# A change to a kernel

A Trainium2 kernel in raw Bass. Each change is traced through the code before it is run; then its result is given, and at the end why.

## The inputs

From the reference program:

~~~python
kernel_name = 'mk_cond_seq_d2_seqx_r2_dc1fb7'
~~~

The reference program's inputs, by name, type and shape:

~~~text
x: float32 [8, 512, 512]
condB_vol: float32 [8]
itok_B_34_63: int32 [8]
fside_Bx16xSxS_0: float32 [8, 16, 512, 512]
mask_Bx1xSxS_bk0: bool [8, 1, 512, 512]
L0_cond_w1: float32 [512, 2048]
L0_cond_b1: float32 [2048]
L0_cond_w2: float32 [2048, 512]
L0_cond_b2: float32 [512]
L0_cond_pd_w: float32 [512, 4]
L0_cond_pd_b: float32 [4]
L0_cond_vqc_w: float32 [2, 4, 3]
L0_cond_pu_w: float32 [4, 512]
L0_cond_pu_b: float32 [512]
L0_cond_q_scale: float32 [1]
L0_cond_ln_g: float32 [512]
L0_cond_ln_b: float32 [512]
L1_cond_W_ada: float32 [512, 1024]
L1_cond_b_ada: float32 [1024]
L1_cond_Wq: float32 [512, 512]
L1_cond_bq: float32 [512]
L1_cond_Wk: float32 [512, 512]
L1_cond_bk: float32 [512]
L1_cond_Wv: float32 [512, 512]
L1_cond_bv: float32 [512]
L1_cond_Wo: float32 [512, 512]
L1_cond_bo: float32 [512]
L1_cond_W1: float32 [512, 2048]
L1_cond_b1: float32 [2048]
L1_cond_W2: float32 [2048, 512]
L1_cond_b2: float32 [512]
L1_cond_g2: float32 [512]
L1_cond_beta2: float32 [512]
~~~

## The kernel

This version passes the check below. Parts that the changes do not touch are left out, as marked.

~~~python
from contextlib import ExitStack
import numpy as np
import concourse.bass as bass
from concourse import mybir
F32 = mybir.dt.float32
F32R = mybir.dt.float32r
BF16 = mybir.dt.bfloat16
U8 = mybir.dt.uint8
I32 = mybir.dt.int32
ALU = mybir.AluOpType
ACT = mybir.ActivationFunctionType
AX = mybir.AxisListType
P = 128
B, S, D, F, H = 8, 512, 512, 2048, 16
HD = D // H
KT = D // P
TT = S // P
FT = F // P
WIRES, LAYERS = 4, 2
# ... lines 20 to 29 left out
Q_SCALE = float(HD) ** -0.5
# ... lines 31 to 38 left out
def wait_apart(eng, passed, *waits):
    for sem, value in waits:
        eng.wait_ge(sem, value)
    eng.sem_inc(passed, 1)
class Chain:
    def __init__(self, eng, sem):
        self.eng, self.sem, self.base, self.n = eng, sem, 0, 0
    def at(self, base):
        self.base, self.n = base, 0
    def step(self, ins):
        self.n += 1
        ins.then_inc(self.sem, 1)
# ... lines 51 to 55 left out
class Setup:
    LOADS = 11
    def __init__(self, nc, ctx, take, keep, t, consts, scratch, banks, w_pass, ada_row, ampt, prob):
        sb = lambda n, s, d=F32: take(f"su_{n}", s, d)
        sem = lambda n: ctx.enter_context(nc.semaphore(f"su_{n}"))
# ... lines 61 to 76 left out
        self.s_in, self.ident_in, self.wada_in, self.bada_in, self.chain, self.reduced, self.sines, self.sigmoid, \
            self.silu, self.gates_set, self.circuit_mm, self.circuit_set, self.ada_mm, self.ada_rows, self.stored = map(sem, (
# ... lines 79 to 82 left out
    def load(self, sp):
# ... lines 84 to 96 left out
        sp.dma_start(self.ada.rearrange("p a n -> p (a n)"), t["L1_cond_b_ada"].partition_broadcast(B)).then_inc(self.bada_in, 16)
    def load_wada(self, sp, half):
        if half == 1:
            sp.wait_ge(self.ada_mm, 1)
# ... lines 101 to 116 left out
    def choices(self, dve, link):
# ... lines 118 to 122 left out
        link(nc.vector.tensor_scalar(keep.q_factor[:, :], keep.take_q[:, :], self.qs[:, 0:1], None, ALU.mult))
    def embedding_angles(self, dve, link):
        nc = self.nc
        link(nc.vector.tensor_copy(self.steps[:, :], self.steps_i[:, :]))
        link(nc.vector.tensor_scalar(self.steps[:, :], self.steps[:, :], 4000.0 / 100.0, None, ALU.mult))
        for k in range(KT):
            link.step(nc.vector.tensor_scalar(self.ang[:, k, :], self.steps[:, :], self.freq[:, k % 2:k % 2 + 1], None, ALU.mult))
# ... lines 130 to 132 left out
    def circuit_phases(self, dve, link):
        nc, vang = self.nc, self.vang
        n = LAYERS * WIRES * DIM
        theta = self.vw[:, :].rearrange("p (g a) -> p g a", a=3)[:, :, 1:2].to_broadcast([DIM, LAYERS * WIRES, DIM])
        link.step(nc.vector.tensor_scalar(vang[:, 0:n].rearrange("p (g b) -> p g b", b=DIM), theta, 0.5, None, ALU.mult))
        for c in range(2):
            link(nc.vector.tensor_tensor(self.vprod[:, c, :], self.vcoef[:, c, :], self.vw[:, :], ALU.mult))
        for c in range(2):
            for d in range(2):
                link(nc.vector.tensor_reduce(vang[:, n + 2 * c + d:n + 2 * c + d + 1], self.vprod[:, c, :], AX.X, ALU.add))
        self.reduce_angle(link, vang[:, :], self.voff[:, :], self.vturn[:, :]).then_inc(self.reduced, 1)
    def gate_products(self, dve, link):
        nc = self.nc
        n = LAYERS * WIRES * DIM
        dve.wait_ge(self.sines, 2)
        g = self.vsin[:, 0:n].rearrange("p (l u v b) -> p l u v b", l=LAYERS, u=2, v=2)
        for l in range(LAYERS):
            link(nc.vector.tensor_tensor(self.pair[:, l, :, :], g[:, l, :, 0, :], g[:, l, :, 1, :], ALU.mult))
        link(nc.vector.tensor_tensor(self.gates[:, :, :], self.pair[:, :, 0, :], self.pair[:, :, 1, :], ALU.mult))
        for c in range(2):
            nc.vector.tensor_scalar(self.rot2[:, c, :], self.gates[:, 1, :], self.vsin[:, n + 1 - c:n + 2 - c], None, ALU.mult)\
                .then_inc(self.gates_set, 1)
    def embedding_silu(self, dve):
        dve.wait_ge(self.sigmoid, 1)
        self.nc.vector.tensor_tensor(self.sig[:, :, :], self.sig[:, :, :], self.sine[:, :, :], ALU.mult).then_inc(self.silu, 1)
    def circuit_out(self, dve, link):
        nc, keep, part = self.nc, self.keep, self.part
        n = LAYERS * WIRES * DIM
# ... lines 161 to 163 left out
        link.step(nc.vector.tensor_scalar(part[:, 0, :], im, sin_b, None, ALU.mult))
        link(nc.vector.tensor_scalar(part[:, 1, :], im, cos_b, None, ALU.mult))
        for i in range(3):
            for column, phase, op in ((0, cos_b, ALU.subtract), (1, sin_b, ALU.add)):
                nc.vector.scalar_tensor_tensor(keep.circuit[:, i, column * DIM:(column + 1) * DIM], re, phase, part[:, column, :],
                                               ALU.mult, op).then_inc(self.circuit_set, 1)
# ... lines 170 to 173 left out
    def ada_out(self, dve, link, half):
        nc, ada = self.nc, self.ada
        dve.wait_ge(self.bada_in, 16)
        dve.wait_ge(self.ada_mm, half + 1)
        bank = self.banks[1 - half][0:B, :]
        if half == 0:
            link(nc.vector.tensor_tensor(ada[:, 0, :], bank, ada[:, 0, :], ALU.add))
            nc.vector.tensor_scalar(ada[:, 0, :], ada[:, 0, :], 1.0, None, ALU.add).then_inc(self.ada_rows, 1)
        else:
            nc.vector.tensor_tensor(ada[:, 1, :], bank, ada[:, 1, :], ALU.add).then_inc(self.ada_rows, 1)
# ... lines 184 to 191 left out
    def circuit_products(self, pe, p_out):
        nc = self.nc
        pe.wait_ge(self.gates_set, 2)
        pe.wait_ge(p_out, 1)
# ... lines 196 to 199 left out
    def ada_product(self, pe, half):
        pe.wait_ge(self.silu, 1)
        pe.wait_ge(self.wada_in, 16 * half + 16)
        for k in range(KT):
            mm = self.nc.tensor.matmul(self.banks[1 - half][0:B, :], self.sig[:, k, :], self.wada[:, k, :],
                                       start=k == 0, stop=k == KT - 1)
        mm.then_inc(self.ada_mm, 1)
# ... lines 207 to 213 left out
KB = 1024
# ... lines 215 to 217 left out
    def at(self, start, name, shape, dtype=F32):
        with ExitStack() as ctx:
            if start:
                ctx.enter_context(self.nc.sbuf_tensor(f"before_{name}", [P, start], U8))
            return ctx.enter_context(self.nc.sbuf_tensor(name, shape, dtype))
    def run(self, start, end):
        here = [start]
        def take(name, shape, dtype=F32):
# ... lines 226 to 232 left out
XTH, XTL, XRES = 128 * KB, 136 * KB, 144 * KB
XIN, W_PASS, ROWS = 152 * KB, 160 * KB, 168 * KB
HIDDEN, STACK = 176 * KB, 188 * KB
ROW, PUB_ROW, PD, PT = 192 * KB, 196 * KB, 198 * KB, 200 * KB
SETUP, SMALL, COLUMNS = 202 * KB, 204 * KB, 204 * KB + 832
def ffn_stage(nc, ctx, mem, banks, small, keep, t, table, scratch, l0, out):
# ... lines 239 to 243 left out
    at = lambda start, n, s, d=F32: mem.at(start, f"{L}_{n}", s, d)
    sem = lambda n: ctx.enter_context(nc.semaphore(f"{L}_{n}"))
    w1h, w1l = at(W1H, "w1h", [P, FT // TT, KT, TT * P], F32R), at(W1L, "w1l", [P, FT // TT, KT, TT * P], F32R)
    w2h, w2l = at(W2H, "w2h", [P, FT, D], F32R), at(W2L, "w2l", [P, FT, D], F32R)
    xin, xres, w_pass = at(XIN, "xin", [P, TT, D]), at(XRES, "xres", [P, TT, D]), at(W_PASS, "w_pass", [P, TT, D])
# ... lines 249 to 252 left out
    row, b2r = at(ROW, "row", [P, D]), at(ROW + 2 * KB, "b2r", [P, D])
    gain, offset = at(ROWS, "gain", [P, D]), at(ROWS + 2 * KB, "offset", [P, D])
    b1c = small("L0_b1c", [P, FT]) if l0 else at(COLUMNS, "b1c", [P, FT])
    stat, mv, power, rstd, shift = keep.stat, keep.mv, keep.power, keep.rstd, keep.shift
    turn, acc, misc = banks[0:2], banks[2:6], banks[6:8]
    first_turn = banks[0:4]
    consts_in, w_hi, w_lo = map(sem, ("consts_in", "w_hi", "w_lo"))
    x_in, xres_in, stored = map(sem, ("x_in", "xres_in", "stored"))
    turned, xt_hi, xt_lo = map(sem, ("turned", "xt_hi", "xt_lo"))
    h_mm, h_act, h_hi, h_lo, y_mm, y_out = map(sem, ("h_mm", "h_act", "h_hi", "h_lo", "y_mm", "y_out"))
    row_added, n_var, n_rstd, n_shift, normed = map(sem, ("row_added", "n_var", "n_rstd", "n_shift", "normed"))
    gained, affine_done, dve_chain = map(sem, ("gained", "affine_done", "dve_chain"))
    passed_dve, passed_pe = sem("passed_dve"), sem("passed_pe")
    if l0:
        pub_row = at(PUB_ROW, "pub_row", [P, D])
# ... lines 268 to 273 stand in the diff
        stack = at(STACK + 2 * KB, "stack", [6 * DIM, S], F32R)
        pdw, pdb = at(COLUMNS, "pdw", [P, KT, WIRES]), small("L0_pdb", [P, WIRES])
        angle, cos_sin = keep.angle, keep.cos_sin
        take = mem.run(SETUP, SMALL)
# ... lines 278 to 286 stand in the diff
        gain0, offset0 = at(XTL, "gain0", [P, D]), at(XTL + 2 * KB, "offset0", [P, D])
        xin0 = at(W2H + 24 * KB, "xin0", [P, TT, D])
    across = lambda n: t[n].partition_broadcast(P)
    g, o = across("L0_cond_ln_g" if l0 else "L1_cond_g2"), across("L0_cond_ln_b" if l0 else "L1_cond_beta2")
    columns = (b1c[:, :], b1.rearrange("(m p) -> p m", p=P))
    wide = [(b2r[:, :], b2.partition_broadcast(P)), (gain[:, :], g), (offset[:, :], o)]
    if l0:
        urgent = [columns]
        behind = (pdw[:, :, :], t["L0_cond_pd_w"].rearrange("(k p) n -> p k n", p=P))
# ... lines 296 to 313 left out
    if not l0:
        passed = [at((W2H, HIDDEN + 8 * KB, W2H + 8 * KB)[c], f"passing{c}", [P, TT, D]) for c in range(EARLY)]
        passing = passed + [(xres, w_pass)[c % 2] for c in range(EARLY, CH)]
    x_count = lambda b: (b - AHEAD) * KT
    if l0:
# ... lines 319 to 321 left out
        ring = [at((W_PASS, XRES)[i // TT] + i % TT * 2 * KB, f"ring{i}", [P, KT, P]) for i in range(2 * TT)]
        ring_in = [sem(f"ring_in{i}") for i in range(2 * TT)]
        x0_in = [sem(f"x0_in{k}") for k in range(KT)]
        urgent_in, pdw_in = map(sem, ("urgent_in", "pdw_in"))
# ... lines 326 to 336 left out
    def on_sync(sp):
# ... lines 338 to 340 left out
            else:
                sp.wait_ge(y_out, b * TT + n)
        def store(b):
            wait_tiles(b, TT)
            sp.dma_start(rows(out[b]), xres[:, :, :]).then_inc(stored, 16)
# ... lines 346 to 351 stand in the diff
            if l0 and last:
                ahead()
            if not first:
                store(b - 1)
                sp.wait_ge(stored, b * 16)
            else:
                sp.wait_ge(w_lo, len(pieces) if l0 else CH)
            sp.dma_start(xres[:, :, :], rows(x_src[b])).then_inc(xres_in, 16)
            if l0 and first:
                setup.load_wada(sp, 1)
                setup.store_rows(sp)
# ... lines 363 to 368 stand in the diff
            def load_piece(n):
                sp.dma_start(piece(n)[3], piece(n)[0]).then_inc(ring_in[n % len(ring)], 16)
            setup.load_ident(sp)
            for k in range(KT):
                cut = slice(k * P, (k + 1) * P)
                sp.dma_start(xin[:, :, cut], rows(x_src[0])[:, :, cut]).then_inc(x0_in[k], 16)
# ... lines 375 to 380 left out
            sp.dma_start(*behind).then_inc(pdw_in, 16)
            setup.load(sp)
# ... lines 383 to 389 left out
            setup.load_wada(sp, 0)
            each_batch(sp, body)
        def early(part):
            if part == 0:
                sp.dma_start(xin0[:, :, :], rows(x_src[0])).then_inc(x_in, 16)
            elif part == 1:
# ... lines 396 to 419 left out
    def on_gpsimd(pool):
# ... lines 421 to 423 left out
        def norm_tile(buf, n, i, g, o):
            pool.wait_ge(normed, n * TT + i + 1)
            nc.gpsimd.tensor_tensor(buf[:, i, :], buf[:, i, :], g, ALU.mult).then_inc(gained, 1)
            pool.wait_ge(gained, n * TT + i + 1)
            nc.gpsimd.tensor_tensor(buf[:, i, :], buf[:, i, :], o, ALU.add).then_inc(affine_done, 1)
# ... lines 429 to 436 left out
        def body(b, first, last):
            if l0 and not first:
                tail(b - 1)
            if not l0 and not last:
                norm(xin, b + 1, gain[:, :], offset[:, :])
# ... lines 442 to 444 left out
            for i in range(TT):
                nc.gpsimd.tensor_tensor(xres[:, i, :], xres[:, i, :], (row if l0 else b2r)[:, :], ALU.add)\
# ... lines 447 to 469 left out
    def on_scalar(act):
# ... lines 471 to 493 left out
            for k in range(KT):
                turn_out_of(b, k)
        def run(beside=None):
            def body(b, first, last):
# ... lines 498 to 505 stand in the diff
                        act.wait_ge(h_lo, b * FT + m - 1)
                    if l0 and first and m == 0:
                        act.wait_ge(urgent_in, 16 * len(urgent))
                    nc.scalar.activation(hid[m % 2][:, :], turn[m % 2][:, :], func, bias=b1c[:, m:m + 1]).then_inc(h_act, 1)
                    if l0 and first and m == 1:
                        inputs()
# ... lines 512 to 516 left out
                    if l0 and first and m == 4:
                        setup.take_sines(act)
                    if l0 and first and m == 5:
                        setup.take_sigmoid(act)
# ... lines 521 to 523 left out
                        norm(xres, 2 * b - 1)
                    if l0 and m == 5:
                        act.wait_ge(p_out, b + 1)
                        nc.scalar.activation(angle[:, :, :], angle[:, :, :], ACT.Sigmoid).then_inc(p_sig, 1)
                    if l0 and m == 6:
# ... lines 529 to 535 stand in the diff
                        nc.scalar.activation(stack[:, :], misc[1][0:6 * DIM, :], ACT.Square).then_inc(prob_hi, 1)
                        nc.scalar.activation(prob, misc[1][2 * DIM:4 * DIM, :], ACT.Square).then_inc(prob_hi, 1)
                    if not l0 and not last and m == 8:
                        norm(xin, b + 1)
                    if l0 and last:
# ... lines 541 to 543 left out
            if l0:
                act.wait_ge(setup.ident_in, 16)
# ... lines 546 to 555 left out
    def on_vector(dve):
        link = Chain(dve, dve_chain)
        setup_link = Chain(dve, setup.chain) if l0 else None
        def split(c, k):
            _, hi, lo = chunks[c]
            dve.wait_ge(w_hi, KT * c + k + 1)
            ins = nc.vector.tensor_tensor(lo[:, k, :], passing[c][:, k, :], hi[:, k, :].bitcast(F32), ALU.subtract)
            if k == KT - 1:
                ins.then_inc(w_lo, 1)
# ... lines 565 to 577 left out
        def norm_mean(n):
# ... lines 579 to 582 left out
            nc.vector.tensor_scalar(mv[:, :, 1], mv[:, :, 1], EPS, None, ALU.add).then_inc(n_var, 1)
        def norm_shift(n):
            dve.wait_ge(n_rstd, n + 1)
            nc.vector.scalar_tensor_tensor(shift[:, :], mv[:, :, 0], -1.0, rstd[:, :], ALU.mult, ALU.mult)\
# ... lines 587 to 592 left out
            for k in range(KT):
                turn_out_of(b, k)
        def circuit_row(b, first):
            if not first:
                dve.wait_ge(row_added, b * TT)
# ... lines 598 to 607 stand in the diff
        def circuit_angles(b):
            dve.wait_ge(p_sig, b + 1)
            link(nc.vector.tensor_scalar(cos_sin[:, 1, :, :], angle[:, :, :], PI, 0.5, ALU.mult, ALU.mult))
            nc.vector.tensor_scalar(cos_sin[:, 0, :, :], cos_sin[:, 1, :, :], -1.0, PI / 2, ALU.mult, ALU.add)\
                .then_inc(halved, 1)
        def circuit_amplitudes(b):
            dve.wait_ge(cs_out, b + 1)
            for h in range(2):
                for i in range(2):
                    one = cos_sin[:, i, :, 2 * h:2 * h + 1].to_broadcast([P, TT, 2])
                    two = cos_sin[:, :, :, 2 * h + 1].rearrange("p c t -> p t c")
                    link(nc.vector.tensor_tensor(pairs[:, h, :, 2 * i:2 * i + 2], one, two, ALU.mult))
            for i in range(4):
                ins = nc.vector.tensor_tensor(amp[:, :, 4 * i:4 * i + 4],
                                              pairs[:, 0, :, i:i + 1].to_broadcast([P, TT, 4]),
                                              pairs[:, 1, :, :], ALU.mult)
                ins.then_inc(amp_out, 1)
# ... lines 625 to 628 left out
        def circuit_add(b, i):
            dve.wait_ge(up_mm, b * TT + i + 1)
            dve.wait_ge(row_added, b * TT + i + 1)
            nc.vector.scalar_tensor_tensor(xres[:, i, :], misc[i % 2][:, :], keep.q_factor[:, bass.ds(b, 1)],
                                           xres[:, i, :], ALU.mult, ALU.add).then_inc(up_added, 1)
        def setup_step(m):
            if m == 1:
                setup.choices(dve, setup_link)
                setup.embedding_angles(dve, setup_link)
            if m == 2:
                setup.circuit_phases(dve, setup_link)
            if m == 5:
                setup.gate_products(dve, setup_link)
            if m == 6:
                setup.embedding_silu(dve)
                dve.wait_ge(consts_in, 16 * len(consts))
                circuit_row(0, True)
            if m == 7:
                setup.circuit_out(dve, setup_link)
            if m == 9:
                setup.ada_out(dve, setup_link, 0)
            if m == 11:
                setup.ada_out(dve, setup_link, 1)
        def run(beside=None):
            if l0:
                nc.vector.memset(pd_zero[:, :, :], 0.0).then_inc(pd_set, 1)
# ... lines 655 to 660 left out
                dve.wait_ge(pdw_in, 16)
                dve.wait_ge(pd_set, 1)
                link(nc.vector.tensor_copy(pd[:, :, :], pd_zero[:, :, :]))
                link(nc.vector.tensor_copy(pd[:, :, 0:WIRES], pdw[:, :, :]))
                nc.vector.tensor_tensor(pd[:, :, WIRES:2 * WIRES], pdw[:, :, :], pd[:, :, 0:WIRES].bitcast(F32),
                                        ALU.subtract).then_inc(pd_set, 1)
# ... lines 667 to 674 stand in the diff
                if l0 and not first:
                    circuit_row(b, first)
                for m in range(FT):
                    dve.wait_ge(h_act, b * FT + m + 1)
# ... lines 679 to 691 left out
                    if l0 and not first:
# ... lines 693 to 697 left out
                        if m == 5:
                            dve.wait_ge(affine_done, b * 2 * TT - TT)
                            norm_stats(xres, 2 * b - 1)
                        if m == 6:
# ... lines 702 to 708 stand in the diff
                            circuit_amplitudes(b)
                        if m == 11:
# ... lines 711 to 716 stand in the diff
                            norm_stats(xin, b + 1)
                        if m == 7:
                            norm_shift(b + 1)
                    if (l0 and last) or (not l0 and first):
# ... lines 721 to 725 left out
                for i in range(TT):
                    if last and not l0:
                        dve.wait_ge(y_mm, b * FT + FT - 1 + i)
                    if l0:
                        dve.wait_ge(up_added, b * TT + i + 1)
                        nc.vector.scalar_tensor_tensor(xres[:, i, :], acc[i][:, :], keep.take_f[:, bass.ds(b, 1)],
                                                       xres[:, i, :], ALU.mult, ALU.add).then_inc(y_out, 1)
                    else:
                        dve.wait_ge(row_added, b * TT + i + 1)
                        nc.vector.tensor_tensor(xres[:, i, :], acc[i][:, :], xres[:, i, :], ALU.add).then_inc(y_out, 1)
                assert link.n == links, (link.n, links)
# ... lines 737 to 743 left out
        def first_tile_stats(i):
            dve.wait_ge(x_in, 16)
# ... lines 746 to 748 left out
    def on_tensor(pe):
        def turn_in(b, k, ahead, buf=xin, x_ready=None):
            if k == 0 and (ahead or not l0):
                if x_ready:
                    x_ready()
                elif l0:
                    pe.wait_ge(x_in, b * 16)
                else:
                    pe.wait_ge(affine_done, b * TT + TT)
            if ahead and k < 2:
                pe.wait_ge(h_act, b * FT - 1 + k)
            if ahead and k >= 2:
                pe.wait_ge(xt_lo, x_count(b) + k - 1)
            if l0 and not ahead:
                pe.wait_ge(x0_in[k], 16)
            for i in range(TT):
                mm = pe.transpose((turn[k % 2] if ahead else first_turn[k])[:, i * P:(i + 1) * P], buf[:, i, k * P:(k + 1) * P], keep.ident[:, :])
            mm.then_inc(turned, 1)
        def up(b, m, first):
# ... lines 768 to 772 left out
            if l0 and first and m == 0:
                for k in range(KT):
# ... lines 775 to 777 left out
                    mm = pe.matmul(turn[0][:, :], w1h[:, c, k, cut], xtl[:, k, :], start=False, stop=k == KT - 1)
                mm.then_inc(h_mm, 1)
# ... lines 780 to 782 left out
        def last_downs(b):
            for m, i in ((14, 0), (14, 1), (14, 2), (15, 0), (14, 3), (15, 1), (15, 2), (15, 3)):
# ... lines 785 to 789 left out
                mm = pe.matmul(acc[i][:, :], hh[m % 2][:, cut], w2l[:, m, :], start=False, stop=m == FT - 1)
                if m == FT - 1:
                    mm.then_inc(y_mm, 1)
        def down(b, m, first):
# ... lines 794 to 797 left out
                pe.wait_ge(y_out, b * TT)
            for i in range(TT):
                cut = slice(i * P, (i + 1) * P)
                pe.matmul(acc[i][:, :], hh[m % 2][:, cut], w2h[:, m, :], start=m == 0, stop=False)
                pe.matmul(acc[i][:, :], hl[m % 2][:, cut], w2h[:, m, :], start=False, stop=False)
# ... lines 803 to 821 stand in the diff
                          start=True, stop=True)\
                    .then_inc(state_mm, 1)
            if m >= 12:
                i = m - 12
                if i == 0:
                    pe.wait_ge(prob_out, b + 1)
                if i == 0 and first:
                    pe.wait_ge(setup.ada_rows, 2)
                if i >= 2:
                    pe.wait_ge(up_added, b * TT + i - 1)
                pe.matmul(misc[i % 2][:, :], stack[:, i * P:(i + 1) * P], keep.zpu[:, :], start=True, stop=True)\
                    .then_inc(up_mm, 1)
        def setup_step(m):
            if m == 6:
                setup.circuit_products(pe, p_out)
            if m == 8:
                pe.wait_ge(setup.circuit_set, 7)
                setup.ada_product(pe, 0)
            if m == 10:
                pe.wait_ge(setup.ada_rows, 1)
            if m == 11:
                setup.ada_product(pe, 1)
        def run(beside=None, x_after=None, x_ready=None):
            def inputs():
                for k in range(KT):
                    pe.matmul(misc[0][:, :], pd[:, k, :], xth[:, k, :], start=k == 0, stop=False)
                    mm = pe.matmul(misc[0][:, :], pd[:, k, :], xtl[:, k, :], start=False, stop=k == KT - 1)
                mm.then_inc(p_mm, 1)
# ... lines 850 to 862 stand in the diff
                    if l0 and first and m == 1:
                        pe.wait_ge(pd_set, 2)
                        inputs()
                    if not l0 and first:
                        beside(m)
# ... lines 868 to 876 left out
                for half in range(2):
                    for k in (2 * half, 2 * half + 1):
                        if not last:
                            turn_in(b + 1, k, True)
                        elif l0:
                            turn_in(b + 1, k, True, x_after, x_ready)
                    down(b, FT - 2 + half, first)
            if l0:
                def zeros(n):
                    for _ in range(n):
                        pe.matmul(misc[0][:, 0:P], pd_zero[:, 0, :], pd_zero[:, 1, :], start=True, stop=True)
                pe.wait_ge(pd_set, 1)
                zeros(10)
                pe.wait_ge(setup.ident_in, 16)
# ... lines 891 to 894 left out
    sems = {n: s for n, s in (("turned", turned), ("xt_lo", xt_lo), ("y_mm", y_mm), ("y_out", y_out), ("h_act", h_act),
                              ("stored", stored), ("affine_done", affine_done), ("w_lo", w_lo), ("x_in", x_in))}
    if l0:
        sems.update(row_set=row_set, row_added=row_added, p_mm=p_mm, up_added=up_added, ada_mm=setup.ada_mm)
# ... lines 899 to 902 left out
def attention_stage(nc, ctx, mem, banks, small, keep, t, scratch, ffn0, ffn1):
    GROUP, BLOCKS, PHASES = 4, H // 4 * TT, H // 4
    UNITS, PHASE, SLOTS = GROUP * BLOCKS, GROUP * TT, 16
# ... lines 906 to 914 left out
    at = lambda start, n, s, d=F32: mem.at(start, f"at_{n}", s, d)
    sem = lambda n: ctx.enter_context(nc.semaphore(f"at_{n}"))
    weight = {n: (at(W1H + i * 8 * KB, f"w{n}h", [P, KT, D], F32R), at(W1L + i * 8 * KB, f"w{n}l", [P, KT, D], F32R))
              for i, n in enumerate("kqvo")}
    xin0, xin8, xres = at(W2H, "xin0", [P, TT, D]), at(W2H + 24 * KB, "xin8", [P, TT, D]), at(XRES, "xres", [P, TT, D])
    xin = [at((W_PASS, XIN)[i] + 4 * KB, f"xin{i + 1}", [P, 2, D]) for i in range(2)]
    nat = [at(W2H + (8 + 8 * i) * KB, f"nat{i}", [P, 4, S], F32R) for i in range(2)]
    v = [at(W2H + 24 * KB, "v0", [P, KT, D]), at(ROWS, "v1", [P, KT, D])]
# ... lines 923 to 925 left out
    cth, ctl = at(W_PASS, "cth", [P, KT, S], F32R), at(XIN, "ctl", [P, KT, S], F32R)
    mask8, mask = at(PUB_ROW, "mask8", [P, TT, S], U8), at(ROW, "mask", [P, TT, S], BF16)
    pt = at(HIDDEN, "pt", [P, GROUP, KT, P])
    over_by, normal = at(PT, "over_by", [P, S]), at(SETUP, "normal", [P, S])
    spread = normal[:, :].rearrange("p (n d) -> p n d", d=HD)
    neg_top, sums, inv = keep.neg_top, keep.sums, keep.inv
    biases = small("at_biases", [P, 3, KT])
    bqc, bkc, bvc = (biases[:, i, :] for i in range(3))
    bor = at(PD, "bor", [P, D])
    turn, score, gen, ctx_ps = banks[0:2], banks[2:6], banks[6], banks[7]
    s0, s1 = ffn0["sems"], ffn1["sems"]
    consts_in, w_hi, w_lo, bq_set = map(sem, ("consts_in", "w_hi", "w_lo", "bq_set"))
    w_in = [sem(f"w_in{i}") for i in range(4)]
    x_in, xres_in, stored, mask_in, mask_set = map(sem, ("x_in", "xres_in", "stored", "mask_in", "mask_set"))
# ... lines 940 to 949 left out
    consts = [(bqc[:, :], columns("bq")), (bkc[:, :], columns("bk")), (bvc[:, :], columns("bv")),
              (bor[:, :], t["L1_cond_bo"].partition_broadcast(P))]
    passing = [at((XIN, W_PASS, XIN, W2H)[c], f"passing{c}", [P, KT, D]) for c in range(4)]
# ... lines 953 to 959 left out
    def sync(sp, f0, f1):
# ... lines 961 to 965 left out
            src = t["fside_Bx16xSxS_0"][b, h:h + 2, u * P:(u + 1) * P, :].rearrange("h p n -> p h n")
            sp.dma_start(bias[:, m % 4 * 4 + 2 * i:m % 4 * 4 + 2 * i + 2, :], src).then_inc(bias_in[m % 4][i], 16)
        def ahead():
            sp.wait_ge(s0["turned"], B * KT)
# ... lines 970 to 976 stand in the diff
            sp.dma_start(mask8[:, :, :], rows(t["mask_Bx1xSxS_bk0"][0, 0])).then_inc(mask_in, 16)
            sp.wait_ge(s0["y_mm"], (B - 1) * FT + TT)
            sp.dma_start(xin0[:, :, :], rows(scratch["x1"][0])).then_inc(x_in, 16)
            for i in range(2):
# ... lines 981 to 983 left out
        f0["start"](ahead)
        for m in range(1, 4):
            sp.wait_ge(s0["y_mm"], (B - 1) * FT + TT * (m + 1))
            for i in range(2):
                load_bias(0, m, i)
            if m == 1:
                sp.wait_ge(s0["turned"], B * KT + KT)
                load_weights(3)
        def body(b, odd, first, last):
            for m in range(BLOCKS):
# ... lines 994 to 996 left out
                elif m == 1:
# ... lines 998 to 1001 left out
                if m == 4 and not last:
# ... lines 1003 to 1006 left out
                    for i in range(2):
                        sp.dma_start(xin[i][:, :, :], rows(scratch["x1"][b + 1])[:, 2 * i:2 * i + 2, :]).then_inc(x_in, 16)
# ... lines 1009 to 1014 left out
                for i in at_once:
                    if i == 0 and first:
                        sp.wait_ge(s0["stored"], 16 * B)
                    elif i == 0:
# ... lines 1019 to 1040 left out
    def gpsimd(pool, f0, f1):
        def add_mask(b, m):
            if m < TT:
                pool.wait_ge(mask_set, b * TT + m + 1)
            for j in range(GROUP):
# ... lines 1046 to 1048 left out
                nc.gpsimd.tensor_tensor(tile, tile, mask[:, m % TT, :], ALU.add).then_inc(masked, 1)
        def body(b, odd, first, last):
            for m in range(BLOCKS):
# ... lines 1052 to 1061 left out
                if m == 13:
                    pool.wait_ge(xres_in, (b + 1) * 16 * TT)
                    for i in range(TT):
                        nc.gpsimd.tensor_tensor(xres[:, i, :], xres[:, i, :], bor[:, :], ALU.add).then_inc(res_ready, 1)
# ... lines 1066 to 1075 left out
    def scalar(act, f0, f1):
# ... lines 1077 to 1088 left out
        def values(b, odd, i, bank, rows_done=False):
            act.wait_ge(v_mm, b * TT + i + 1)
            if rows_done:
                act.wait_ge(s0["affine_done"], B * 2 * TT)
            nc.scalar.activation(v[odd][:, i, :], bank[:, :], ACT.Copy).then_inc(v_out, 1)
        def exp(b, m, j):
# ... lines 1095 to 1097 left out
            nc.scalar.activation(tile, tile, ACT.Exp, bias=neg_top[:, n % SLOTS:n % SLOTS + 1], scale=-1.0,
                                 accum_out=sums[:, n:n + 1]).then_inc(exped, 1)
# ... lines 1100 to 1188 left out
    def vector(dve, f0, f1):
        def split(c, k):
            _, hi, lo = chunks[c]
            dve.wait_ge(w_hi, KT * c + k + 1)
            if c == 1:
                ins = nc.vector.scalar_tensor_tensor(lo[:, k, :], passing[c][:, k, :], Q_SCALE, hi[:, k, :].bitcast(F32),
                                                     ALU.mult, ALU.subtract)
            else:
                ins = nc.vector.tensor_tensor(lo[:, k, :], passing[c][:, k, :], hi[:, k, :].bitcast(F32), ALU.subtract)
            if k == KT - 1:
                ins.then_inc(w_lo, 1)
        def set_mask(b, u, first):
            if u == 0:
                dve.wait_ge(mask_in, b * 16 + 16)
            if first:
                dve.wait_ge(s0["row_added"], B * TT)
            else:
                dve.wait_ge(masked, b * UNITS - UNITS + GROUP * (BLOCKS - TT + u + 1))
            nc.vector.tensor_scalar(mask[:, u, :], mask8[:, u, :], MASKED, None, ALU.mult).then_inc(mask_set, 1)
# ... lines 1208 to 1210 left out
        def nat_lo_of(b, tile, query, bank):
            dve.wait_ge(nat_hi, nat_count(b, tile, query))
            hi, lo = (QH, QL) if query else (KH, KL)
            nc.vector.scalar_tensor_tensor(nat[tile % 2][:, lo, :], bank[:, :], (bqc if query else bkc)[:, tile:tile + 1],
                                           nat[tile % 2][:, hi, :].bitcast(F32), ALU.add, ALU.subtract).then_inc(nat_lo, 1)
        def output(b, i, bank):
            dve.wait_ge(o_mm, b * TT + i + 1)
            dve.wait_ge(res_ready, b * TT + i + 1)
            nc.vector.tensor_tensor(xres[:, i, :], bank[:, :], xres[:, i, :], ALU.add).then_inc(o_out, 1)
        def scores(b, m, j):
# ... lines 1221 to 1223 left out
            nc.vector.tensor_tensor_reduce(bias[:, slot, :], score[j][:, :], bias[:, slot, :], -1.0, -MASKED,
                                           ALU.add, ALU.min, neg_top[:, slot:slot + 1]).then_inc(scored, 1)
# ... lines 1226 to 1230 left out
        def inverse(b, phase, alone=False):
# ... lines 1232 to 1234 left out
            nc.vector.reciprocal(inv[:, :], sums[:, phase * PHASE:(phase + 1) * PHASE]).then_inc(inv_set, 1)
            dve.wait_ge(inv_set, b * PHASES + phase + 1)
            nc.vector.tensor_copy(spread, inv[:, :].unsqueeze(2).to_broadcast([P, PHASE, HD])).then_inc(spread_set, 1)
        def normalize(b, phase):
            dve.wait_ge(pv_mm, b * BLOCKS + TT * phase + TT)
            dve.wait_ge(over_out, b * PHASES + phase + 1)
            nc.vector.tensor_tensor(normal[:, :], ctx_ps[:, :], over_by[:, :], ALU.mult).then_inc(normed, 1)
        def context_lo(b, phase):
            dve.wait_ge(ct_hi, b * PHASES + phase + 1)
            nc.vector.scalar_tensor_tensor(ctl[:, phase, :], normal[:, :], bvc[:, phase:phase + 1],
                                           cth[:, phase, :].bitcast(F32), ALU.add, ALU.subtract).then_inc(ct_lo, 1)
        def beside(m):
# ... lines 1247 to 1249 left out
            if m == 8:
                dve.wait_ge(consts_in, 16 * len(consts))
                nc.vector.tensor_scalar(bqc[:, :], bqc[:, :], Q_SCALE, None, ALU.mult).then_inc(bq_set, 1)
# ... lines 1253 to 1336 left out
    def tensor(pe, f0, f1):
        ALL = range(3 * KT)
        def part(out, steps, operands):
            for s in steps:
                k, term = divmod(s, 3)
                ah, al, bh, bl = operands(k)
                mm = pe.matmul(out, al if term == 1 else ah, bl if term == 2 else bh, start=s == 0, stop=s == 3 * KT - 1)
            return mm
        def turn_x(b, k, bank, last=False):
            if k == 0 and last:
                pe.wait_ge(s1["affine_done"], TT)
            elif k == 0:
                pe.wait_ge(x_in, b * 32 + 16)
            for i in range(TT):
                tile = xin8[:, i, :] if last else xin[i // 2][:, i % 2, :]
                mm = pe.transpose(bank[:, i * P:(i + 1) * P], tile[:, k * P:(k + 1) * P], keep.ident[:, :])
            mm.then_inc(x_mm, 1)
        def project(odd, tile, query, steps, bank):
            wh, wl = weight["q" if query else "k"]
            cut = slice(tile * P, (tile + 1) * P)
            mm = part(bank[:, :], steps, lambda k: (wh[:, k, cut], wl[:, k, cut], xth[odd][:, k, :], xtl[odd][:, k, :]))
            if steps[-1] == 3 * KT - 1:
                mm.then_inc(nat_mm, 1)
        def values(odd, i, steps, bank):
            wh, wl = weight["v"]
            cut = slice(i * P, (i + 1) * P)
            mm = part(bank[:, :], steps, lambda k: (xth[odd][:, k, cut], xtl[odd][:, k, cut], wh[:, k, :], wl[:, k, :]))
            if steps[-1] == 3 * KT - 1:
                mm.then_inc(v_mm, 1)
        def output(b, i, steps, bank):
# ... lines 1367 to 1373 left out
            mm = part(bank[:, :], steps, lambda k: (cth[:, k, cut], ctl[:, k, cut], wh[:, k, :], wl[:, k, :]))
            if steps[-1] == 3 * KT - 1:
                mm.then_inc(o_mm, 1)
        def over(b, phase):
            pe.wait_ge(spread_set, b * PHASES + phase + 1)
            pe.wait_ge(pt_even, b * (UNITS // 2) + 2 * (TT * phase + TT))
            for u in range(TT):
                mm = pe.transpose(turn[0][:, u * P:(u + 1) * P], normal[:, u * P:(u + 1) * P], keep.ident[:, :])
            mm.then_inc(over_mm, 1)
        def scores(b, m, first=False):
# ... lines 1384 to 1388 left out
            for q, k in ((QH, KH), (QL, KH), (QH, KL)):
                for j in range(GROUP):
                    head = nat[tile % 2][j * HD:(j + 1) * HD, :, :]
                    mm = pe.matmul(score[j][:, :], head[:, q, u * P:(u + 1) * P], head[:, k, :],
                                   start=(q, k) == (QH, KH), stop=k == KL)
                    if k == KL:
                        mm.then_inc(score_mm, 1)
        def context(b, odd, m, first):
# ... lines 1397 to 1403 left out
            for k in range(KT):
                for j in range(GROUP):
                    h = GROUP * tile + j
                    mm = pe.matmul(ctx_ps[j * HD:(j + 1) * HD, u * P:(u + 1) * P], v[odd][:, k, h * HD:(h + 1) * HD],
                                   pt[:, j, k, :], start=k == 0, stop=k == KT - 1)
            mm.then_inc(pv_mm, 1)
        def turn_unit(b, m, j, first):
# ... lines 1411 to 1416 left out
            for k in range(KT):
                mm = pe.transpose(turn[n % 2][:, k * P:(k + 1) * P], bias[:, n % SLOTS, k * P:(k + 1) * P], keep.ident[:, :])
            mm.then_inc(turned, 1)
# ... lines 1420 to 1437 left out
        def beside(b, odd, m, j, first, last):
            some = range(3 * j, 3 * j + 3)
            keys = FIRST_KEYS if first else KEYS
            if last and 6 <= m < 10:
                query, done = divmod(m - 6, 2)
# ... lines 1443 to 1465 left out
        f0["run"](x_after=xin0, x_ready=lambda: pe.wait_ge(x_in, 16))
        pe.wait_ge(s0["xt_lo"], B * KT + KT)
        pe.wait_ge(s0["up_added"], B * TT)
# ... lines 1469 to 1478 left out
        pe.wait_ge(s0["y_out"], B * TT)
# ... lines 1480 to 1530 left out
        self.sums = small("sums", [P, H * TT])
        self.angle, self.cos_sin = small("angle", [P, TT, WIRES]), small("cos_sin", [P, 2, TT, WIRES])
# ... lines 1533 to 1535 left out
def build(nc, t, consts, out):
# ... lines 1537 to 1539 left out
    with ExitStack() as ctx, nc.allow_non_contiguous_dma(reason="small bias vectors as columns"):
# ... lines 1541 to 1544 left out
        banks = [ctx.enter_context(nc.psum_tensor(f"bank{i}", [P, 512], F32)) for i in range(8)]
        first = ffn_stage(nc, ctx, mem, banks, small, keep, t, consts, scratch, True, scratch["x1"])
        last = ffn_stage(nc, ctx, mem, banks, small, keep, t, consts, scratch, False, out)
# ... lines 1548 to 1619 left out
~~~

## The check

Each version is built for the chip and then run in the instruction-level simulator with its race detector on. The run must end, and the outputs must be finite and agree with the reference within bounds. A version can fail by a data race, a semaphore race, a deadlock, NaN or inf, wrong values, a read of memory that it has not written, or a refusal by the build. The simulator fills memory that was never written with NaN and refuses most reads of bytes that still belong to an earlier tile.

## Change 1, to the kernel above

~~~diff
--- before.py
+++ after.py
@@ -268,6 +268,9 @@
         ada_row = at(ROWS + 4 * KB, "ada_row", [P, 2, D])
         pd = at(PD, "pd", [P, KT, P], F32R)
         pd_zero = row[:, :].rearrange("p (k n) -> p k n", k=KT)
+        pd_rows = at(W_PASS, "pd_rows", [P, D * WIRES])
+        pd_of = pd_rows[:, :].rearrange("p (d w) -> p w d", w=WIRES)
+        product = at(PT, "product", [P, D])
         pt = at(PT, "pt", [2 * WIRES, S])
         amp_prob = at(STACK, "amp_prob", [4 * DIM, S])
         ampt, prob = amp_prob[0:DIM, :], amp_prob[2 * DIM:4 * DIM, :]
@@ -278,9 +281,9 @@
         pairs = take("L0_pairs", [P, 2, TT, 4])
         amp = keep.amp
         setup = Setup(nc, ctx, take, keep, t, table, scratch, misc, w_pass, ada_row, prob[0:WIRES, :], ampt)
-        pd_set, p_mm, pt_out, p_turned, p_out, p_sig, halved, cs_out, amp_out, amp_turned, ampt_out, state_mm, \
+        pd_set, p_mm, pt_out, p_there, p_out, p_sig, halved, cs_out, amp_out, amp_there, ampt_out, state_mm, \
             prob_hi, prob_out, up_mm, up_added, row_set, ada_in = map(sem, (
-                "pd_set", "p_mm", "pt_out", "p_turned", "p_out", "p_sig", "halved", "cs_out", "amp_out", "amp_turned",
+                "pd_set", "p_mm", "pt_out", "p_there", "p_out", "p_sig", "halved", "cs_out", "amp_out", "amp_there",
                 "ampt_out", "state_mm", "prob_hi", "prob_out", "up_mm", "up_added", "row_set", "ada_in"))
     else:
         consts2_in = sem("consts2_in")
@@ -346,6 +349,8 @@
         def load_x(b):
             sp.dma_start(xin[:, :, :], rows(x_src[b])).then_inc(x_in, 16)
         def batch(b, first, last, ahead=None):
+            if l0 and not first:
+                sp.wait_ge(p_there, b + 1)
             if not last and (l0 or not first):
                 sp.wait_ge(turned, x_count(b) + KT)
                 load_x(b + 1)
@@ -363,6 +368,9 @@
             if l0:
                 sp.dma_start(ada_row[:, :, :].rearrange("p a n -> p (a n)"),
                              scratch["ada"][b].partition_broadcast(P)).then_inc(ada_in, 16)
+            if l0 and first:
+                sp.wait_ge(setup.ada_mm, 2)
+                sp.dma_start(pd_rows[:, :], t["L0_cond_pd_w"].rearrange("d w -> (d w)").partition_broadcast(P)).then_inc(pdw_in, 16)
         def start(ahead):
             def body(b, first, last):
                 batch(b, first, last, ahead)
@@ -498,8 +506,6 @@
                 def inputs():
                     act.wait_ge(p_mm, b + 1)
                     nc.scalar.activation(pt[:, :], misc[0][0:2 * WIRES, :], ACT.Copy).then_inc(pt_out, 1)
-                if l0 and not first:
-                    inputs()
                 for m in range(FT):
                     act.wait_ge(h_mm, b * FT + m + 1)
                     if not (first and m < 2):
@@ -529,7 +535,7 @@
                         act.wait_ge(halved, b + 1)
                         nc.scalar.activation(cos_sin[:, :, :, :], cos_sin[:, :, :, :], ACT.Sin).then_inc(cs_out, 1)
                     if l0 and m == 10:
-                        act.wait_ge(amp_turned, b + 1)
+                        act.wait_ge(amp_there, b + 1)
                         nc.scalar.activation(ampt, misc[0][0:DIM, :], ACT.Copy).then_inc(ampt_out, 1)
                     if l0 and m == 11:
                         act.wait_ge(state_mm, b + 1)
@@ -598,10 +604,20 @@
             link(nc.vector.tensor_scalar(row[:, :], b2r[:, :], keep.take_f[:, bass.ds(b, 1)], None, ALU.mult))
             nc.vector.scalar_tensor_tensor(row[:, :], pub_row[:, :], keep.q_factor[:, bass.ds(b, 1)], row[:, :],
                                            ALU.mult, ALU.add).then_inc(row_set, 1)
-        def circuit_inputs(b):
-            dve.wait_ge(p_turned, b + 1)
-            halves = misc[1][:, 0:TT * 2 * WIRES].rearrange("p (t a w) -> p t w a", t=TT, a=2)
-            link(nc.vector.tensor_reduce(angle[:, :, :], halves, AX.X, ALU.add))
+        def sum_inputs(b, t, w):
+            ins = nc.vector.tensor_tensor_reduce(product[:, :], xin[:, t, :], pd_of[:, w, :], 1.0, 0.0, ALU.mult, ALU.add,
+                                                 angle[:, t, w:w + 1])
+            if (t, w) == (TT - 1, WIRES - 1):
+                ins.then_inc(p_there, 1)
+            else:
+                link(ins)
+        def circuit_inputs(b, first):
+            if first:
+                dve.wait_ge(p_there, 1)
+                halves = misc[1][:, 0:TT * 2 * WIRES].rearrange("p (t a w) -> p t w a", t=TT, a=2)
+                link(nc.vector.tensor_reduce(angle[:, :, :], halves, AX.X, ALU.add))
+            else:
+                dve.wait_ge(p_there, b + 1)
             link(nc.vector.tensor_tensor(angle[:, :, :], angle[:, :, :],
                                          pdb[:, :].unsqueeze(1).to_broadcast([P, TT, WIRES]), ALU.add))
             nc.vector.tensor_scalar(angle[:, :, :], angle[:, :, :], 10.0, -10.0, ALU.min, ALU.max).then_inc(p_out, 1)
@@ -667,8 +683,9 @@
             ahead = link.n
             def body(b, first, last):
                 if l0:
-                    links = 1 + 2 + 1 + 4 + (0 if first else 4 * TT)
-                    link.at(ahead if first else ahead + 8 + (b - 1) * (8 + 4 * TT))
+                    sums = 0 if last else TT * WIRES - 1
+                    links = sums + (1 + 2 + 1 + 4 if first else 1 + 1 + 1 + 4 + 4 * TT)
+                    link.at(ahead if first else ahead + 8 + TT * WIRES - 1 + (b - 1) * (7 + 4 * TT + TT * WIRES - 1))
                 else:
                     links = 0 if last else 2 * TT
                     link.at(ahead + b * 2 * TT)
@@ -702,7 +719,7 @@
                             norm_shift(2 * b - 1)
                     if l0:
                         if m == 3:
-                            circuit_inputs(b)
+                            circuit_inputs(b, first)
                         if m == 5:
                             circuit_angles(b)
                         if m == 7:
@@ -711,6 +728,14 @@
                             circuit_halves(b)
                         if m >= 12:
                             circuit_add(b, m - 12)
+                        if m == (14 if first else 8) and not last:
+                            dve.wait_ge(x_in, b * 16 + 16)
+                            if first:
+                                dve.wait_ge(pdw_in, 32)
+                        many = 0 if last else {14: 6, 15: 10}.get(m, 0) if first else 2 if m >= 8 else 0
+                        done = (0 if m == 14 else 6) if first else 2 * m - 16
+                        for n in range(done, done + many):
+                            sum_inputs(b + 1, n // WIRES, n % WIRES)
                     if not l0 and not last:
                         if m == 5:
                             dve.wait_ge(x_in, b * 16 + 32)
@@ -803,19 +828,17 @@
                 mm = pe.matmul(acc[i][:, :], hh[m % 2][:, cut], w2l[:, m, :], start=False, stop=m == FT - 1)
             mm.then_inc(y_mm, 1)
         def circuit(b, m, first):
-            if m == 2:
-                if not first:
-                    pe.wait_ge(up_added, b * TT)
-                wait_apart(pe, passed_pe, (pt_out, b + 1))
+            if m == 2 and first:
+                pe.wait_ge(pt_out, 1)
                 for i in range(TT):
                     mm = pe.transpose(misc[1][:, i * 2 * WIRES:(i + 1) * 2 * WIRES], pt[:, i * P:(i + 1) * P],
                                       keep.ident[0:2 * WIRES, 0:2 * WIRES])
-                mm.then_inc(p_turned, 1)
+                mm.then_inc(p_there, 1)
             if m == 9:
                 pe.wait_ge(amp_out, b * 4 + 4)
                 for i in range(TT):
                     mm = pe.transpose(misc[0][0:DIM, i * P:(i + 1) * P], amp[:, i, :], keep.ident[:, :])
-                mm.then_inc(amp_turned, 1)
+                mm.then_inc(amp_there, 1)
             if m == 11:
                 wait_apart(pe, passed_pe, (ampt_out, b + 1))
                 pe.matmul(misc[1][0:6 * DIM, :], keep.circuit[:, :, :].rearrange("p i j -> p (i j)"), ampt,
@@ -850,13 +873,9 @@
             def body(b, first, last):
                 if l0 and not first:
                     pe.wait_ge(xt_lo, b * KT + KT)
-                if l0:
-                    if not first:
-                        pe.wait_ge(up_added, b * TT)
-                        inputs()
-                elif first:
+                elif not l0 and first:
                     x_ready()
-                else:
+                elif not l0:
                     pe.wait_ge(xt_lo, x_count(b) + KT)
                 for m in range(FT):
                     up(b, m, first)
@@ -970,7 +989,7 @@
             load_weights(0)
             sp.wait_ge(s0["ada_mm"], 2)
             load_weights(1)
-            sp.wait_ge(s0["p_mm"], B)
+            sp.wait_ge(s0["p_mm"], 1)
             for dst, src in consts:
                 sp.dma_start(dst, src).then_inc(consts_in, 16)
             sp.wait_ge(s0["row_set"], B)
~~~

### Trace

1. The hunks, in order.
 - Buffers: adds `pd_rows` (W_PASS, 8 KB) with view `pd_of`, and `product` (PT, 2 KB).
 - Names: `p_turned` becomes `p_there`, and `amp_turned` becomes `amp_there`.
 - SP: each L0 batch after the first begins with `sp.wait_ge(p_there, b + 1)`.
 - SP: batch 0 gains a wait on `ada_mm` 2 and a DMA into `pd_rows` on `pdw_in`.
 - ACT: the copy of misc[0] to `pt` stays only in batch 0.
 - DVE: `sum_inputs` forms `angle` from `xin` and `pd_of`, and `circuit_inputs` splits by `first`.
 - DVE: link totals and bases change. Sums are placed at m 14..15 (first) or 8..15.
 - PE: transposes of `pt` run only in batch 0. `inputs()` for later batches and two `up_added` waits go.
 - Attention SP: `p_mm` wait changes from B to 1.

2. Addresses. `pd_rows` is 512*4*4 = 8192 bytes, from 160 KB to 168 KB, where ROWS starts. `product` is 2048 bytes, from 200 KB to 202 KB, where SETUP starts. Both overlay existing regions, so there is no growth.

3. Is W_PASS free when `pd_rows` lands? Earlier contents are ring slots 0..3 and the setup's `w_pass`, evidently the wada buffer. In SP order the ring loads precede `load_wada(sp, 0)`. Half 1 waits `ada_mm` 1. The new DMA follows `sp.wait_ge(setup.ada_mm, 2)`, which the last matmul of `ada_product(pe, 1)` increments; a semaphore attached to the matmul fires on its completion. The setup's allocation lines are left out, but the attention's load of `passing1` into W_PASS rests on the same value.

4. When is W_PASS overwritten? `ahead()` runs in SP's batch 7, after `sp.wait_ge(p_there, 8)`. `p_there` gets one increment from PE in batch 0 and one from DVE's n = 15 for each of batches 1..7: total 8. So value 8 means that all reads of `pd_rows` and `xin` have ended. Both `passing0` at XIN and `passing1` at W_PASS come after it.

5. `xin` lifetime. In batch b, DVE waits `x_in` at b*16 + 16, which is what `turn_in(b + 1)` asks: 16 for batch 1, 64 for batch 4. SP's next overwrite, `load_x(b + 2)`, is in batch b+1 after `p_there >= b + 2`, exactly 1 + (b + 1). In batch 0 DVE reads no `xin`, so `load_x(1)` needs no new wait. The last trip has `many` = 0 and skips the waits.

6. Can `p_there`, with two incrementing engines, be met by the wrong one? DVE passes `p_there >= 1` at m == 3 of batch 0, when only PE can have incremented. DVE's first increment comes later on the same stream. DVE's step to b+2 needs `x_in` of batch b+1, which SP issues only after passing its own wait at b+1. Every step is ordered.

7. `pdw_in` is shared by two DMAs. The Trainium skill's DMA page warns that two DMAs in flight on one semaphore can satisfy a wait early. Here the first has reached 16 before DVE sets `pd_set` to 2. PE waits for that before `inputs()` at m == 1, and `ada_mm` 2 comes from m == 11. The second is issued only afterwards, so 32 means both landed.

8. Deadlock in batch 0? DVE at m == 14 waits for `x_in` 16 and `pdw_in` 32. SP reaches the load after `load_wada` half 1 (`ada_mm` 1, PE m == 8), `store_rows` (after DVE m == 11) and `ada_mm` 2 (PE m == 11). The store's lines are left out, but its rows exist from m == 11. None of these depends on m 14. In batch b >= 1, SP waits on sums from DVE's batch b-1, whose `x_in` value was issued in SP's batch b-1. No cycle closes.

9. Sum indices. First: m 14 gives n 0..5, m 15 gives 6..15. Later: m 8 gives 0,1; m 11 gives 6,7; m 15 gives 14,15. Sixteen each, covering t, w in 0..3.

10. Links. First: 8 + 15 = 23. Middle: row 1, add 1, angles 1, amplitudes 4, norm 16, sums 15 = 38. Last: 23. Base for b is ahead + 23 + (b - 1)*38, so b = 7 starts at ahead + 251 = ahead + 23 + 6*38. The assertion agrees with the visible calls. The code after the loop (tail) is left out; base plus n at the end still equals the real count.

11. The new instruction. `tensor_tensor_reduce` is already called as (out, in0, in1, scale, initial, op0, op1, accumulator). With 1.0, 0.0, mult, add it gives the dot product. `pd_rows` holds d*4 + w, and the view takes w then d with step 4, so both inputs are [P, 512]. All operands are fp32 in SBUF starting at partition 0, so the quadrant hazard of two SBUF inputs does not arise.

12. Same-engine hazards. Does the add in `circuit_inputs` read a stale `angle`? The Trainium skill says that VectorE's drain does not make a read after write safe. Fifteen sums go through `link(ins)`, where plain calls evidently wait as against `step`; the body of the call is left out. The sixteenth increments `p_there`, and DVE waits for b + 1 before the add. `product` repeats are covered likewise.
 Writes of the next `angle` at m 8 come after `circuit_angles(b)` at m 5, itself linked and after ACT's `p_sig`.

13. `product` over `pt`: ACT writes `pt` and PE reads it in batch 0. DVE waited for PE's `p_there` at m == 3, well before m == 14. No later batch writes `pt`.

14. Removed `up_added` waits: can PE now overwrite misc[0] while DVE reads it in `circuit_add(b - 1, 2)`? PE's next write there is at m == 9 after `amp_out` b*4 + 4. DVE produced that after the end of batch b-1, where `dve.wait_ge(up_added, b * TT + i + 1)` covered all four adds. misc[1] is written at m == 11 after `ampt_out`, which follows `amp_there`, which follows `amp_out`. Both banks are ordered, for ACT's readers as well, through the `prob_out` wait ahead of the previous batch's `up_mm` matmuls.

15. Attention's `p_mm` at 1: the target `bor` lies over `pd`, which PE now reads only in the batch 0 `inputs()`. PE increments `p_mm` exactly once, so B would have hung and 1 is right. The dict exports `p_mm`; any other waiter through the dict would be in left-out lines, and the one printed is adjusted.

16. Values: fp32 products summed in fp32 replace the hi/lo split, so precision does not fall materially. The bias add and clamp are unchanged.

17. Weighing. No fault was found. The riskiest access is DVE reading `xin` and `pd_rows` while SP refills those regions; `sp.wait_ge(p_there, b + 1)` closes it, and `pdw_in` 32 closes the first read. The residue is in unseen setup and tail lines. The forecast is a pass.

Verdict before the run: it passes the check (chance of passing: 85 in 100).

### Result

The version passed the check.

## Why change 1 passed

A near version failed with a data race:

~~~text
RaceCondition: Single-core race (core 0)
WRITE(L0_product) without proper synchronization with prior op WRITE(L0_product) which is DVE instruction #146, but this WRITE is only synchronized with DVE instructions through #143.
Prior Instruction I-5329 : DVE TENSOR_TENSOR_REDUCE wait:S[L0_pdw_in]>=32 out=[dt.float32@L0_product_set:[[512, 128], [1, 512]], dt.float32@angle_set:[[16, 128], [1, 1]]] in=[dt.float32@L0_xin_set:[[2048, 128], [1, 512]], dt.float32@L0_pd_rows_set:[[2048, 128], [4, 512]], 0, 1] isa_opcode=174 verify=True op_name=TENSOR_TENSOR_REDUCE rd1_en=True subdim=0 shape=CustomDveShape.TTSS imm2=0.0 row=1 perf_max=0 stateful=False 
[cut]
~~~

From that version to this one:

~~~diff
--- before.py
+++ after.py
@@ -610,4 +610,6 @@
             if (t, w) == (TT - 1, WIRES - 1):
                 ins.then_inc(p_there, 1)
+            else:
+                link(ins)
         def circuit_inputs(b, first):
             if first:
@@ -682,6 +684,7 @@
             def body(b, first, last):
                 if l0:
-                    links = 1 + 2 + 1 + 4 if first else 1 + 1 + 1 + 4 + 4 * TT
-                    link.at(ahead if first else ahead + 8 + (b - 1) * (7 + 4 * TT))
+                    sums = 0 if last else TT * WIRES - 1
+                    links = sums + (1 + 2 + 1 + 4 if first else 1 + 1 + 1 + 4 + 4 * TT)
+                    link.at(ahead if first else ahead + 8 + TT * WIRES - 1 + (b - 1) * (7 + 4 * TT + TT * WIRES - 1))
                 else:
                     links = 0 if last else 2 * TT
@@ -730,7 +733,7 @@
                             if first:
                                 dve.wait_ge(pdw_in, 32)
-                        sums = 0 if last else {14: 6, 15: 10}.get(m, 0) if first else 2 if m >= 8 else 0
+                        many = 0 if last else {14: 6, 15: 10}.get(m, 0) if first else 2 if m >= 8 else 0
                         done = (0 if m == 14 else 6) if first else 2 * m - 16
-                        for n in range(done, done + sums):
+                        for n in range(done, done + many):
                             sum_inputs(b + 1, n // WIRES, n % WIRES)
                     if not l0 and not last:
~~~

Consecutive calls of `sum_inputs` all write the same scratch, `product[:, :]`, on one engine. Nothing reads that buffer, so no data dependence brings a wait with it. The version holds because fifteen of the sixteen sums per batch go through `link(ins)`, and the sixteenth does `ins.then_inc(p_there, 1)`, met by `dve.wait_ge(p_there, b + 1)` before the next batch's sums.

The near version lacked that `else: link(ins)`. Its message names two writes of `L0_product`: the prior one is DVE #146, carrying `wait:S[L0_pdw_in]>=32`, so it is the first sum of batch 0. The later write was synchronized only through #143. The text is cut before it prints the later instruction; likely it is the next sum.

The rule comes from the message: program order on DVE does not order two writes of the same bytes for the checker. The Trainium skill says that the drain does not make a same-engine read after write safe; on a write after write it does not say.

Linking adds fifteen chain increments to each batch but the last, so the count moves too: 8 + 15 = 23 first, 7 + 16 + 15 = 38 in the middle, 23 last. `link.at(...)` and `links` carry these values, and `assert link.n == links` agrees.

The trace in hindsight. The forecast was right. Step 12 decided it: it closes the `product` repeats by `link(ins)`, which the near version shows to be needed, and `p_there`, though in five words; step 17 ranked the refill of `xin` and `pd_rows` as riskier. Step 10's counts 23, 38, 23 and 251 recount correctly.

Step 5 is false in "In batch 0 DVE reads no `xin`": DVE there reads it 16 times, 6 at m 14 and 10 at m 15, holding batch 1's rows; it is batch 0's rows that DVE does not read. Step 4 overstates in "all reads of `pd_rows` and `xin` have ended": `p_there` 8 ends DVE's reads only, and PE's transposes of `xin` are closed by `sp.wait_ge(s0["turned"], B * KT)` in `ahead()`.

Step 12 guessed the body of the chain's call, and steps 3, 8 and 14 leaned on left-out setup, store and `prob_out` lines; the pass settles these for the simulator only. No chip run: not run.

To carry over. When a change adds a run of VectorE instructions that share one throwaway output, check that each write is waited for before the next, even if nothing reads the buffer, and that every added chain increment appears in the chain's base and total.
